# A change to a kernel

A Trainium2 kernel in raw Bass. Each change is traced through the code before it is run; then its result is given, and at the end why.

## The inputs

The reference program's inputs, by name, type and shape:

~~~text
x: float32 [64, 64, 256]
ctx_1024: float32 [64, 256, 256]
L0_xattn_ln_gamma: float32 [256]
L0_xattn_ln_beta: float32 [256]
L0_xattn_w_q: float32 [256, 1024]
L0_xattn_w_kv: float32 [256, 2048]
L0_xattn_w_out: float32 [1024, 256]
L0_xattn_b_out: float32 [256]
L0_xattn_gate: float32 [1]
L0_attn_w_qkv: float32 [256, 768]
L0_attn_w_out: float32 [256, 256]
L0_attn_b_out: float32 [256]
L0_attn_void_q: float32 [1, 16, 1, 16]
L0_attn_void_k: float32 [1, 16, 1, 16]
L0_attn_void_v: float32 [1, 16, 1, 16]
L0_attn_attention_trace: float32 [16, 1, 1]
L0_attn_temperature_factor: float32 [16, 1, 1]
L0_ffn_controller: float32 [256, 16, 4]
L0_ffn_f1: float32 [256, 16, 4, 64]
L0_ffn_f2: float32 [16, 4, 64, 256]
L0_ffn_bias: float32 [16, 4, 64]
L1_xattn_wq: float32 [256, 256]
L1_xattn_wk: float32 [256, 256]
L1_xattn_wv: float32 [256, 256]
L1_xattn_wo: float32 [256, 256]
L1_xattn_rel_bias: float32 [32, 16]
L1_attn_W_Iq: float32 [256, 128]
L1_attn_W_Ik: float32 [256, 128]
L1_attn_W_Iw: float32 [256, 4]
L1_attn_gate_bias: float32 [4]
L1_attn_head_bias: float32 [16]
L1_attn_W_q: float32 [256, 256]
L1_attn_W_k: float32 [256, 256]
L1_attn_W_v: float32 [256, 256]
L1_attn_W_gv: float32 [256, 256]
L1_attn_W_go: float32 [256, 256]
L1_attn_W_o: float32 [256, 256]
L1_attn_variance_ema: float32 []
L1_ffn_CB: float32 [256, 256]
L1_ffn_SCB: float32 [256]
L1_ffn_bias: float32 [256]
~~~

## The kernel

This version passes the check below. Parts that the changes do not touch are left out, as marked.

~~~python
import numpy as np
from contextlib import ExitStack
import concourse.bass as bass
from concourse import mybir
from concourse.alu_op_type import AluOpType as ALU
F32 = mybir.dt.float32
ACT = mybir.ActivationFunctionType
AX = mybir.AxisListType.X
P = 128
D = 256
DH = D // P
SQ = 64
SK = 256
BPR = P // SQ
KT = SK // P
CT = BPR * KT
# ... lines 17 to 21 left out
HS = 32
J = P // HS
T = H // J
EPS = 1e-5
IH = 4
SINK = 4
K_BASE, K_MIN = 128, 32
DROPS = SQ - K_MIN
BUCKETS, MAX_DISTANCE = 32, 128
SPAN = SQ + SK
LEAST = -88.0
TINY = float(np.finfo(np.float32).tiny)
DROPPED = -4.0
BARRED_BELOW = -3.5
NE = 16
ES = 4
EX = NE * ES
EP = EX // 2
F = 64
GR = P // NE
CR = 8
G = CR * GR
GP = G // 2
class Event:
    def __init__(self, sem, per, head):
        self.sem, self.per, self.head = sem, per, head
    def at(self, r, k):
        return r * self.per + (k + self.head)
# ... lines 50 to 56 stand in the diff
    out_rows = out.rearrange("b s d -> (b s) d")
    ctx_rows = ctx.rearrange("b s d -> (b s) d")
    CHUNKS = ROUNDS // CR
    x_after_b = nc.dram_tensor("x_after_b", (B * SQ, D), F32, kind="Internal").ap()
    x_after_a = nc.dram_tensor("x_after_a", (B * SQ, D), F32, kind="Internal").ap()
    stack = ExitStack()
    with stack:
        def sb(name, shape, where=stack):
            return where.enter_context(nc.sbuf_tensor(name, [P, *shape], F32))
        def sem(name):
            return stack.enter_context(nc.semaphore(name))
        events = {"pe": [], "dve": [], "act": [], "pool": [], "dma": []}
        def event_of(engine, head=1):
            def event(sem, per):
                events[engine].append(Event(sem, per, head))
                return events[engine][-1]
            return event
        pe_event, dve_event, act_event, pool_event = map(event_of, ("pe", "dve", "act", "pool"))
        dma_event = event_of("dma", 16)
        banks = stack.enter_context(nc.psum_tensor("banks", [P, 8, 512], F32))
        ident = sb("ident", [P])
        neg_half = sb("neg_half", [1])
        consts_loaded = sem("consts_loaded")
        zeros_set = sem("zeros_set")
        wq2 = sb("wq2", [DH, T, J, HS])
        wk2 = sb("wk2", [DH, T, J, HS])
        wv2 = sb("wv2", [DH, D])
        wo2 = sb("wo2", [DH, D])
# ... lines 85 to 102 left out
        A = lambda name, shape: sb(name, shape, a_mem)
# ... lines 104 to 120 left out
        x_in = A("x_in", [D])
        x_res = A("x_res", [D])
        c_in = A("c_in", [CT, D])
# ... lines 124 to 135 left out
        cT = A("cT", [DH, CT * P])
        kT = A("kT", [IT, CT * P])
        v = A("v", [CT, INNER])
# ... lines 139 to 167 left out
        cc_in = C("cc_in", [CT, D])
        ccT = C("ccT", [DH, CT * P])
        k2T = C("k2T", [T, CT * P])
        v2 = C("v2", [CT, D])
# ... lines 172 to 354 left out
        a_x_loaded = dma_event(sem("a_x_loaded"), 16)
        a_ctx_loaded = dma_event(sem("a_ctx_loaded"), 16)
        a_x_stored = dma_event(sem("a_x_stored"), 16)
        a_ctx_used = pe_event(sem("a_ctx_used"), 1)
        a_x_copied = dve_event(sem("a_x_copied"), 1)
# ... lines 360 to 414 left out
        def _(sp):
# ... lines 416 to 422 left out
            def load_tokens(r):
                sp.dma_start(c_in[:, :, :], ctx_rows[bass.ts(r, CT * P), :].rearrange("(t p) d -> p t d", p=P))\
                  .then_inc(a_ctx_loaded.sem, 16)
                sp.dma_start(x_in[:, :], x_rows[bass.ts(r, P), :]).then_inc(a_x_loaded.sem, 16)
            load(ident[:, :], consts["ident"])
            load_tokens(0)
            halves = lambda w: w.rearrange("(h p) n -> p h n", p=P)
            load_a(wkv0[:, :, :], halves(L0x["w_kv"]))
            load_a(wq0[:, :, :], halves(L0x["w_q"]))
            load_a(g0[:, :], L0x["ln_gamma"].partition_broadcast(P))
            load_a(b0[:, :], L0x["ln_beta"].partition_broadcast(P))
            load_a(bo0[:, :], L0x["b_out"].partition_broadcast(P))
            load_a(gate0[:, :], L0x["gate"].partition_broadcast(P))
            load_a(wo0[:, :, :], halves(L0x["w_out"]))
            sp.wait_ge(a_pads_zeroed, 2)
            for h in range(DH):
                for qk in range(2):
                    load_a(wqk_pad[:, h, qk].rearrange("p t j c -> p (t j) c")[:, :, 0:HD],
                           halves(L0a["w_qkv"])[:, h, qk * D:(qk + 1) * D].rearrange("p (n c) -> p n c", c=HD))
            load_a(wv1[:, :, :], halves(L0a["w_qkv"])[:, :, 2 * D:3 * D])
            load_a(wo1[:, :, :], halves(L0a["w_out"]))
            load_a(bo1[:, :], L0a["b_out"].partition_broadcast(P))
            load_a(void_v[:, :], L0a["void_v"].rearrange("a h b c -> (a h b c)").partition_broadcast(P))
            for j in range(J):
                for t in range(T):
                    load_a(void_k[HS * j:HS * j + HD, t, j, t:t + 1],
                           L0a["void_k"][0, J * t + j, 0, :].rearrange("(c a) -> c a", a=1))
                for dst, src in ((trace, L0a["attention_trace"]), (tfac, L0a["temperature_factor"])):
# ... lines 451 to 456 stand in the diff
            rel_dram = nc.dram_tensor("rel_dram", (H, SPAN), F32, kind="Internal").ap()
            load(rel_bias_sb, L1x["rel_bias"], c_small_loaded)
            load(bucket_sb, consts["bucket_of_distance"], c_small_loaded)
            for j in range(J):
                load(head_gate[:, j, :], L1a["head_bias"].rearrange("(t j) -> j t", j=J)[j].partition_broadcast(P),
                     c_small_loaded, allow_slow_non_contiguous=True)
            load(avg_inv[:, :], L1a["variance_ema"].partition_broadcast(P), c_small_loaded)
            for h in range(DH):
                for pad, w in ((wq2, L1x["wq"]), (wk2, L1x["wk"])):
                    load_c(pad[:, h].rearrange("p t j c -> p (t j) c")[:, :, 0:HD],
                           halves(w)[:, h, :].rearrange("p (n c) -> p n c", c=HD))
            for dst, src in ((wv2, L1x["wv"]), (wo2, L1x["wo"]), (w_iw, L1a["W_Iw"]), (wv3, L1a["W_v"]), (wgv3, L1a["W_gv"]),
                             (wgo3, L1a["W_go"]), (wo3, L1a["W_o"])):
                load_c(dst[:, :, :], halves(src))
            for n, (wi, w) in enumerate(((L1a["W_Iq"], L1a["W_q"]), (L1a["W_Ik"], L1a["W_k"]))):
                load_c(w_index[:, :, n, :], halves(wi))
                load_c(w_qk3[:, :, n, :], halves(w))
            load_c(gate_bias[:, :], L1a["gate_bias"].partition_broadcast(P))
            for dst, name in ((rope_cos, "rope_cos"), (rope_sin, "rope_sin"), (causal, "causal"), (excluded, "excluded"),
                              (drop_below, "drop_below")):
                load_c(dst[:, :], consts[name])
            sp.wait_ge(rel_moved, 1)
            sp.dma_start(rel_dram, rel_row_sb).then_inc(rel_stored, 16)
            sp.wait_ge(rel_stored, 16)
            for q in range(SQ):
# ... lines 482 to 499 stand in the diff
                store_a(r)
# ... lines 501 to 510 stand in the diff
                load(dst, src, b_weights_loaded, **how)
            def load_xb(c, i):
                sp.dma_start(xb_in[:, i % 2, :], x_after_a[bass.ds(c * (CR * P) + i * P, P), :]).then_inc(xb_loaded[i % 2].sem, 16)
            load(controller[:, :, :], halves(ffn["controller"].rearrange("d t s -> d (t s)")), b_small_loaded)
            load(tie[:, :], consts["tie"].partition_broadcast(P), b_small_loaded)
            load(own_group[:, :], consts["own_group"], b_small_loaded)
            load_b(f1[:, :, :, :], ffn["f1"].rearrange("(h p) t s f -> p h (t s) f", p=P))
            for e in range(2):
                load_b(f2[e * F:(e + 1) * F, :, :],
                       ffn["f2"].rearrange("t (s e) f d -> e f (t s) d", e=2)[e])
                load_b(expert_bias[e * F:(e + 1) * F, :],
                       ffn["bias"].rearrange("t (s e) f -> e f (t s)", e=2)[e], allow_slow_non_contiguous=True)
            with sp.Fori(0, CHUNKS) as c:
                for i in range(CR):
                    if i >= 2:
                        sp.wait_ge(xnb_ready.sem, xnb_ready.at(c, i - 1))
                    elif i == 0:
                        sp.wait_ge(xnb_ready.sem, xnb_ready.at(c, 0))
                    load_xb(c, i)
                for i in range(CR):
                    rows = bass.ds(c * (CR * P) + i * P, P)
                    if i >= 2:
                        sp.wait_ge(xb_out_ready.sem, xb_out_ready.at(c, i - 1))
                    elif i == 0:
                        sp.wait_ge(logits_made.sem, logits_made.at(c, CR))
                    sp.dma_start(xb_res[:, i % 2, :], x_after_a[rows, :]).then_inc(xb_again[i % 2].sem, 16)
                    if i >= 1:
                        before = bass.ds(c * (CR * P) + (i - 1) * P, P)
                        sp.wait_ge(xb_out_ready.sem, xb_out_ready.at(c, i))
                        sp.dma_start(x_after_b[before, :], xb_out[:, (i - 1) % 2, :]).then_inc(xb_stored[(i - 1) % 2].sem, 16)
                sp.wait_ge(xb_out_ready.sem, xb_out_ready.at(c, CR))
# ... lines 542 to 551 stand in the diff
                  .then_inc(c_ctx_loaded.sem, 16)
                sp.dma_start(cx_in[:, :], x_after_b[bass.ts(r, P), :]).then_inc(c_x_loaded.sem, 16)
            def load_c_next(r):
                sp.wait_ge(c_ctx_used.sem, c_ctx_used.at(r - 1, 1))
                sp.wait_ge(c_x_copied.sem, c_x_copied.at(r - 1, 1))
                load_tokens_c(r)
            def store_c(r):
                sp.wait_ge(c_out_ready.sem, c_out_ready.at(r, 1))
                sp.dma_start(out_rows[bass.ts(r, P), :], cx_out[:, :]).then_inc(c_x_stored.sem, 16)
            load_tokens_c(0)
            load(cb[:, :, :], halves(L1f["CB"]), cb_loaded)
            load(cb_scale[:, :], L1f["SCB"].partition_broadcast(P), cb_loaded)
            load(cb_bias[:, :], L1f["bias"].partition_broadcast(P), cb_loaded)
            load_c_next(1)
            with sp.Fori(0, ROUNDS - 2) as r:
                load_c_next(r + 2)
                store_c(r)
            store_c(ROUNDS - 2)
            store_c(ROUNDS - 1)
            sp.wait_ge(c_x_stored.sem, c_x_stored.at(ROUNDS, 0))
        @block.gpsimd
        def _(pool):
            for event in events["pool"]:
                pool.sem_inc(event.sem, event.head)
            pool.memset(wqk_pad[:, :, :, :, :, :], 0.0)
            pool.memset(void_k[:, :, :, :], 0.0).then_inc(a_pads_zeroed, 1)
            pool.memset(wq2[:, :, :, :, :], 0.0)
            pool.memset(wk2[:, :, :, :, :], 0.0).then_inc(a_pads_zeroed, 1)
            pool.memset(neg_half[:, :], -0.5).then_inc(zeros_set, 1)
            pool.wait_ge(zeros_set, 1)
            def cross_a(r):
                for k in range(2):
                    pool.wait_ge(var_ready.sem, var_ready.at(r, k + 1))
                    pool.tensor_tensor(rstd[:, :], var_eps[:, :], neg_half[:, :], ALU.pow).then_inc(rstd_ready.sem, 1)
            def self_a(r):
                pool.wait_ge(var1_ready.sem, var1_ready.at(r, 1))
                pool.tensor_tensor(rstd1[:, :], var_eps1[:, :], neg_half[:, :], ALU.pow).then_inc(rstd1_ready.sem, 1)
            cross_a(0)
            with pool.Fori(0, ROUNDS - 1) as r:
# ... lines 591 to 605 stand in the diff
            def cross_c(r):
                pool.wait_ge(var2_ready.sem, var2_ready.at(r, 1))
                pool.tensor_tensor(rstd2[:, :], var_eps2[:, :], neg_half[:, :], ALU.pow).then_inc(rstd2_ready.sem, 1)
            def head_c(r):
                pool.wait_ge(var3_ready.sem, var3_ready.at(r, 1))
                pool.tensor_tensor(c_rstd[:, :], c_var_eps[:, :], neg_half[:, :], ALU.pow).then_inc(rstd3_ready.sem, 1)
            def tail_c(r):
                pool.wait_ge(c_var_ready.sem, c_var_ready.at(r, 1))
                pool.tensor_tensor(c_rstd[:, :], c_var_eps[:, :], neg_half[:, :], ALU.pow).then_inc(c_rstd_ready.sem, 1)
            cross_c(0)
            head_c(0)
            with pool.Fori(0, ROUNDS - 1) as r:
                cross_c(r + 1)
                head_c(r + 1)
                tail_c(r)
            tail_c(ROUNDS - 1)
        @block.tensor
        def _(pe):
            for event in events["pe"]:
                pe.sem_inc(event.sem, event.head)
            def round_a(r, attend, ahead, context_ahead):
                counts = {"left": 0, "right": 0, "act": 0, "dve": 0}
                if not ahead:
                    counts.update(left=-1, right=-1)
                sides = {"left": (left, left_made, left_moved, r + 1), "right": (right, right_made, right_moved, r + 1),
                         "act": (for_act, act_made, act_moved, r), "dve": (for_dve, dve_made, dve_moved, r)}
                def fill(side, make):
                    bank, made, moved, n = sides[side]
# ... lines 634 to 653 left out
                def context(n):
                    pe.wait_ge(a_ctx_loaded.sem, a_ctx_loaded.at(n, 16))
                    for h, side in enumerate(("left", "right")):
                        def make(bank):
                            for t in range(CT):
                                last = pe.transpose(bank[:, tile(t)], c_in[:, t, tile(h)], ident[:, :])
# ... lines 660 to 664 left out
                    pe.nop().then_inc(a_ctx_used.sem, 1)
# ... lines 666 to 789 left out
                    pe.wait_ge(o1_ready.sem, o1_ready.at(r, 1))
                    fill("act", transposes(o1n, DH))
                def own_projection():
                    moved("act")
                    fill("dve", products([(slice(0, D), lambda h: o1T[:, h, :], lambda h: wo1[:, h, :])]))
                if not attend:
                    pe.sem_inc(right_made.sem, 1)
                    counts["right"] += 1
                    context(0)
                heads()
                steps = ((ahead, lambda: values(0, "left")), (attend, rows), (ahead, lambda: values(1, "left")),
                         (attend, projection), (ahead, lambda: values(2, "left")), (ahead, lambda: values(3, "right")),
                         (attend, own_x), (ahead, lambda: values(4, "left")), (attend, own_queries_keys),
                         (ahead, lambda: values(5, "right")), (attend, own_values), (attend, own_scores),
                         (ahead, lambda: values(6, "left")), (ahead, lambda: values(7, "right")), (attend, own_probs),
                         (ahead, normal_x), (attend, own_outputs), (ahead, queries), (attend, own_rows),
                         (context_ahead, lambda: context(r + 2)), (attend, own_projection))
                for wanted, step in steps:
                    if wanted:
                        step()
                check_counts(counts, attend, ahead, context_ahead)
            pe.wait_ge(c_small_loaded, 16 * (3 + J))
            pe.matmul(rel_ps, rel_bias_sb, bucket_sb, start=True, stop=True).then_inc(rel_made, 1)
            pe.wait_ge(rel_moved, 1)
            pe.wait_ge(consts_loaded, 16)
            pe.wait_ge(a_weights_loaded, n_a_weights[0])
            round_a(-1, False, True, True)
            with pe.Fori(0, ROUNDS - 2) as r:
# ... lines 818 to 825 stand in the diff
                    pe.wait_ge(xnb_ready.sem, xnb_ready.at(c, i + 1))
                    pe.wait_ge(xnbT_ready.sem, xnbT_ready.at(c, i))
                    for h in range(DH):
                        last = pe.transpose(xnbT_ps[:, h * P:(h + 1) * P], xnb[:, i, h * P:(h + 1) * P], ident[:, :])
                    last.then_inc(xnbT_made.sem, 1)
                    pe.wait_ge(permT_ready.sem, permT_ready.at(c, i))
                    pe.wait_ge(xnbT_ready.sem, xnbT_ready.at(c, i + 1))
                    for h in range(DH):
                        last = pe.matmul(logits_ps[0:EX, :], controller[:, h, :], xnbT[:, i % 2, h, :],
                                         start=h == 0, stop=h == DH - 1)
                    last.then_inc(logits_made.sem, 1)
                def token_rows(i):
                    pe.wait_ge(perm_ready.sem, perm_ready.at(c, i))
                    pe.wait_ge(permT_ready.sem, permT_ready.at(c, i + 1))
                    pe.transpose(perm_ps, permT[:, i % 2, :], ident[:, :]).then_inc(perm_made.sem, 1)
                def select(i):
                    pe.wait_ge(sel_ready.sem, sel_ready.at(c, i))
                    pe.wait_ge(perm_ready.sem, perm_ready.at(c, i + 1))
                    for h in range(DH):
                        last = pe.matmul(sel_ps[:, h, :], xnb[:, i, h * P:(h + 1) * P],
                                         perm[:, i % 2].rearrange("p g e -> p (g e)"), start=True, stop=True)
                    last.then_inc(sel_made.sem, 1)
                    pe.wait_ge(expertsT_ready.sem, expertsT_ready.at(c, i))
                    for j in range(J):
                        last = pe.transpose(expertsT_ps[:, j * P:(j + 1) * P],
                                            perm[:, i % 2, 2 * j:2 * j + 2].rearrange("p g e -> p (g e)"), ident[:, :])
                    last.then_inc(expertsT_made.sem, 1)
                pe.wait_ge(xb_out_ready.sem, xb_out_ready.at(c, 0))
# ... lines 854 to 879 left out
                        for m in range(8):
                            ep = 8 * q + m
                            last = pe.matmul(banks[:, 2 + 2 * e + n % 2, m * G:(m + 1) * G],
                                             f2[e * F:(e + 1) * F, ep, h * P:(h + 1) * P],
                                             innerT[e * F:(e + 1) * F, ep, :], start=True, stop=True)
                        last.then_inc(interT_made.sem, 1)
                pe.wait_ge(even_moved.sem, even_moved.at(c, DH * 4))
                pe.wait_ge(odd_moved.sem, odd_moved.at(c, DH * 4))
                for n in range(GP // 2):
                    if n >= 2:
                        moved = (inter_act, inter_dve)[n % 2]
                        pe.wait_ge(moved.sem, moved.at(c, n // 2))
                    for m in range(2):
                        g = 2 * (2 * n + m)
                        for h in range(DH):
                            k = m * DH + h
                            last = pe.transpose(banks[:, 6 + n % 2, k * P:(k + 1) * P],
                                                interT[:, h, g:g + 2, :].rearrange("p g e -> p (g e)"), ident[:, :])
                    last.then_inc(inter_made.sem, 1)
                pe.wait_ge(inter_act.sem, inter_act.at(c, GP // 4))
                pe.wait_ge(inter_dve.sem, inter_dve.at(c, GP // 4))
                for i in range(CR):
                    if i >= 2:
                        pe.wait_ge(xb_out_ready.sem, xb_out_ready.at(c, i - 1))
                    for j in range(J):
                        last = pe.matmul(banks[:, i % 2, 0:D], expertsT[:, i, j, :], inter[:, J * i + j, :],
                                         start=j == 0, stop=j == J - 1)
                    last.then_inc(moe_made.sem, 1)
# ... lines 908 to 915 stand in the diff
            def round_c(r, cross, own):
                sides = {"left": (left, c_left_made, {"act": c_left_moved}, r + 1),
                         "right": (right, c_right_made, {"act": c_right_moved}, r + 1),
                         "head_left": (left, head_left_made, {"act": head_left_moved}, r + 1),
                         "head_right": (right, head_right_made, {"dve": head_right_moved}, r + 1),
                         "tail": (tail_bank, tail_made, {"act": tail_act_moved, "dve": tail_dve_moved}, r)}
                movers = {"left": "act", "right": "act", "head_left": "act", "head_right": "dve", "tail": "dve"}
                counts = {(side, by): 0 for side in sides for by in sides[side][2]}
                def moved(side):
                    event = sides[side][2][movers[side]]
                    pe.wait_ge(event.sem, event.at(sides[side][3], counts[side, movers[side]]))
                def fill(side, make, by="act"):
                    moved(side)
                    movers[side] = by
                    counts[side, by] += 1
                    make(sides[side][0]).then_inc(sides[side][1].sem, 1)
                def transposes(src, n, base=0):
                    def make(bank):
                        for t in range(n):
                            last = pe.transpose(bank[:, t * P:(t + 1) * P], src[:, (base + t) * P:(base + t + 1) * P], ident[:, :])
                        return last
                    return make
                def product(lhs, rhs, cols):
                    def make(bank):
                        for h in range(DH):
                            last = pe.matmul(bank[:, cols], lhs(h), rhs(h), start=h == 0, stop=h == DH - 1)
                        return last
                    return make
# ... lines 944 to 949 left out
                def context():
# ... lines 951 to 953 left out
                    for h, side in enumerate(("left", "right")):
                        def make(bank):
                            for t in range(CT):
# ... lines 957 to 962 left out
                def keys(ts):
                    if ts[0] == 0:
                        moved("left")
                        moved("right")
                    for t in ts:
                        fill(("left", "right")[t % 2], product(lambda h: wk2[:, h, t].rearrange("p j c -> p (j c)"),
                                                               lambda h: ccT[:, h, :], slice(0, CT * P)))
# ... lines 970 to 1142 left out
            with pe.Fori(0, ROUNDS - 1) as r:
                round_c(r, True, True)
            round_c(ROUNDS - 1, False, True)
        @block.scalar
        def _(act):
# ... lines 1148 to 1192 left out
                    move("act", o1T[:, :, :], two, DH)
                if not attend:
                    context()
                for i in range(IT):
                    if attend:
                        exponentials(i)
                    if ahead:
                        keys(i)
                steps = ((ahead, lambda: values(0)), (attend, lambda: move("left", oT[:, 0:4, :], parts=4)),
                         (ahead, lambda: values(1)), (ahead, lambda: values(2)), (attend, own_x),
                         (ahead, lambda: values(4)), (attend, own_queries), (attend, own_values),
                         (ahead, lambda: values(6)), (attend, own_exp), (attend, own_probs),
                         (ahead, lambda: move("left", xnT[:, :, :], two, DH)),
                         (ahead, lambda: move("left", qT[:, 0:4, :], parts=4, scale=D0 ** -0.5)),
                         (attend, own_rows), (context_ahead, context))
                for wanted, step in steps:
                    if wanted:
                        step()
                check_counts(counts, attend, ahead, context_ahead)
            act.wait_ge(rel_made, 1)
            act.activation(rel_row_sb, rel_ps[:, 0:SPAN], ACT.Copy).then_inc(rel_moved, 1)
            act.wait_ge(a_weights_loaded, n_a_weights[0])
            act.wait_ge(c_head_clamped, 1)
            act.activation(head_gate[:, :, :], head_gate[:, :, :], ACT.Exp, scale=-1.0).then_inc(c_head_exp, 1)
            act.activation(tanh_gate0[:, :], gate0[:, :], ACT.Tanh).then_inc(a_setup, 1)
            act.wait_ge(a_setup, 3)
            round_a(-1, False, True, True)
            with act.Fori(0, ROUNDS - 2) as r:
# ... lines 1221 to 1228 stand in the diff
            act.wait_ge(phase_a_done, 4)
            def chunk_b(c):
                act.wait_ge(inter_made.sem, inter_made.at(c, 0))
                for i in range(CR + 2):
                    if i < CR:
                        act.wait_ge(xnbT_made.sem, xnbT_made.at(c, i + 1))
                        if i >= 2:
                            act.wait_ge(logits_made.sem, logits_made.at(c, i - 1))
                        act.activation(xnbT[:, i % 2], xnbT_ps.rearrange("p (h n) -> p h n", h=DH), ACT.Copy)\
                           .then_inc(xnbT_ready.sem, 1)
                    if i >= 2:
                        act.wait_ge(sel_made.sem, sel_made.at(c, i - 1))
                        for h in range(DH):
                            last = act.activation(selT[:, h, :, (i - 2) * GR:(i - 1) * GR],
                                                  sel_ps[:, h, :].rearrange("p (g e) -> p e g", g=GR), ACT.Copy)
                        last.then_inc(sel_ready.sem, 1)
                by_pair = interT.rearrange("p h g (n e) -> p h e n g", e=2)
                for n in range(DH * 4):
                    h, q = n // 4, n % 4
                    act.wait_ge(interT_made.sem, interT_made.at(c, 2 * n + 1))
                    act.activation(by_pair[:, h, 0, 8 * q:8 * q + 8], banks[:, 2 + n % 2, :].rearrange("p (n g) -> p n g", g=G),
                                   ACT.Copy).then_inc(even_moved.sem, 1)
                for n in range(0, GP // 2, 2):
                    act.wait_ge(inter_made.sem, inter_made.at(c, n + 1))
                    act.activation(inter[:, 2 * n:2 * n + 2, :].rearrange("p a b -> p (a b)"), banks[:, 6, :], ACT.Copy)\
# ... lines 1254 to 1261 stand in the diff
            def round_c(r, cross, own):
                sides = {"left": (left, c_left_made, c_left_moved, r + 1), "right": (right, c_right_made, c_right_moved, r + 1),
                         "head_left": (left, head_left_made, head_left_moved, r + 1),
                         "tail": (tail_bank, tail_made, tail_act_moved, r)}
                counts = {side: 0 for side in sides}
                two = slice(0, DH * P)
                def made(side, skip=0):
                    _, event, _, n = sides[side]
                    counts[side] += 1 + skip
                    act.wait_ge(event.sem, event.at(n, counts[side]))
                def move(side, dst, cols=slice(0, 512), parts=None, func=ACT.Copy, skip=0, **how):
                    made(side, skip)
                    src = sides[side][0][:, cols]
                    if parts:
                        src = src.rearrange("p (h n) -> p h n", h=parts)
                    act.activation(dst, src, func, **how).then_inc(sides[side][2].sem, 1)
                def context():
                    move("left", ccT[:, 0, :])
                    move("right", ccT[:, 1, :])
                def keys(ts):
                    if ts[0] == 0:
                        act.wait_ge(s2_made.sem, s2_made.at(r + 1, 0))
                        act.wait_ge(o2_made.sem, o2_made.at(r + 1, 0))
                    for t in ts:
                        move(("left", "right")[t % 2], k2T[:, t, :])
                def values(n):
                    move(("left", "right")[n], v2[:, 2 * n:2 * n + 2, :], parts=2)
                def queries():
# ... lines 1290 to 1363 left out
            with act.Fori(0, ROUNDS - 1) as r:
                round_c(r, True, True)
            round_c(ROUNDS - 1, False, True)
        @block.vector
        def _(dve):
# ... lines 1369 to 1386 left out
            def round_a(r, attend, ahead, context_ahead):
# ... lines 1388 to 1419 left out
                def normal_x():
                    dve.wait_ge(a_x_loaded.sem, a_x_loaded.at(r + 1, 16))
                    dve.tensor_copy(x_res[:, :], x_in[:, :]).then_inc(a_x_copied.sem, 1)
                    dve.wait_ge(a_x_copied.sem, a_x_copied.at(r + 1, 1))
# ... lines 1424 to 1491 left out
                    dve.wait_ge(o1_made.sem, o1_made.at(r, 1))
                    for n in range(2):
                        last = dve.tensor_tensor(pair(o1[:, :], n), pair(o1[:, :], n), pair(o1_ps[:, n, :], n), ALU.add)
                    then(last, "own")
                    dve.tensor_tensor(per_head(o1n[:, :]), per_head(o1[:, :]), by_jt(m1[:, :]), ALU.mult)\
                       .then_inc(o1_ready.sem, 1)
                def own_result():
                    made("dve")
                    moved("dve", dve.tensor_tensor(o1[:, :], for_dve[:, 0:D], bo1[:, :], ALU.add))
                    dve.wait_ge(a_x_stored.sem, a_x_stored.at(r, 0))
                    dve.tensor_tensor(x_out[:, :], o1[:, :], x_mid[:, :], ALU.add).then_inc(x_out_ready.sem, 1)
                    dve.wait_ge(x_out_ready.sem, x_out_ready.at(r, 1))
                if not attend:
                    dve.sem_inc(right_moved.sem, 1)
                    counts["right"] += 1
                    context()
                steps_in_order = ((attend, heads), (attend, own_norm), (ahead, lambda: values(3)), (attend, own_keys),
                                  (ahead, lambda: values(5)), (ahead, normal_x), (attend, own_scores),
                                  (ahead, lambda: values(7)), (attend, own_sums), (attend, own_outputs),
                                  (ahead, queries), (context_ahead, context), (attend, own_result))
                for wanted, step in steps_in_order:
                    if wanted:
                        step()
                check_counts(counts, attend, ahead, context_ahead)
                assert steps == {"cross": dve_step.per * ahead, "own": dve1_step.per * attend}, steps
            round_a(-1, False, True, True)
            with dve.Fori(0, ROUNDS - 2) as r:
# ... lines 1519 to 1526 stand in the diff
            dve.wait_ge(b_small_loaded, 48)
            dve.memset(permT[:, :, :], 0.0).then_inc(b_pads_zeroed, 1)
            dve.wait_ge(b_pads_zeroed, 1)
            def chunk_b(c):
                steps = [0]
                def then(ins):
                    steps[0] += 1
                    ins.then_inc(b_step.sem, 1)
                    dve.wait_ge(b_step.sem, b_step.at(c, steps[0]))
                def norm(i):
                    loaded = xb_loaded[i % 2]
                    dve.wait_ge(loaded.sem, loaded.at(c, 16 * (i // 2 + 1)))
                    then(dve.bn_stats(b_stats[:, :], xb_in[:, i % 2, :]))
                    dve.tensor_copy(b_var_eps[:, :], b_stats[:, 0:1])
                    then(dve.bn_aggr(b_mean_var[:, :], b_stats[:, :]))
                    dve.tensor_scalar(b_var_eps[:, :], b_mean_var[:, 1:2], EPS, None, ALU.add).then_inc(b_var_ready.sem, 1)
                    dve.wait_ge(b_rstd_ready.sem, b_rstd_ready.at(c, i + 1))
                    dve.tensor_scalar(xnb[:, i, :], xb_in[:, i % 2, :], b_mean_var[:, 0:1], b_rstd[:, :],
                                      ALU.subtract, ALU.mult).then_inc(xnb_ready.sem, 1)
                    dve.wait_ge(xnb_ready.sem, xnb_ready.at(c, i + 1))
                def choose(i):
                    lg = logits[0:EX, :].rearrange("p (g t) -> p g t", t=NE)
                    dve.wait_ge(logits_made.sem, logits_made.at(c, i + 1))
                    then(dve.tensor_tensor(lg, logits_ps[0:EX, :].rearrange("p (g t) -> p g t", t=NE),
                                           bc(tie[0:EX, :], 1, GR), ALU.add))
                    then(dve.tensor_reduce(top[0:EX, :], lg, AX, ALU.max))
                    if i >= 2:
# ... lines 1554 to 1575 left out
                        own_groups(i - 1)
                    if i >= 2:
                        move_expertsT(i - 2)
                dve.wait_ge(b_weights_loaded, n_b_weights[0])
                for q in range(4):
                    tile = innerT[:, 8 * q:8 * q + 8, :]
                    dve.wait_ge(inner_made.sem, inner_made.at(c, q + 1))
                    dve.tensor_tensor(tile, banks[:, q % 2, :].rearrange("p (n g) -> p n g", g=G),
                                      bc(expert_bias[:, 8 * q:8 * q + 8], 2, G), ALU.add).then_inc(inner_read.sem, 1)
                    dve.wait_ge(inner_read.sem, inner_read.at(c, q + 1))
                    dve.tensor_scalar(tile, tile, 0.0, None, ALU.max).then_inc(inner_ready.sem, 1)
                by_pair = interT.rearrange("p h g (n e) -> p h e n g", e=2)
                for n in range(DH * 4):
                    h, q = n // 4, n % 4
                    dve.wait_ge(interT_made.sem, interT_made.at(c, 2 * n + 2))
                    dve.tensor_copy(by_pair[:, h, 1, 8 * q:8 * q + 8], banks[:, 4 + n % 2, :].rearrange("p (n g) -> p n g", g=G))\
                       .then_inc(odd_moved.sem, 1)
                for n in range(1, GP // 2, 2):
                    dve.wait_ge(inter_made.sem, inter_made.at(c, n + 1))
                    dve.tensor_copy(inter[:, 2 * n:2 * n + 2, :].rearrange("p a b -> p (a b)"), banks[:, 7, :])\
                       .then_inc(inter_dve.sem, 1)
                for i in range(CR):
                    again, stored = xb_again[i % 2], xb_stored[i % 2]
                    dve.wait_ge(again.sem, again.at(c, 16 * (i // 2 + 1)))
                    dve.wait_ge(stored.sem, stored.at(c, 16 * (i // 2)))
                    dve.wait_ge(moe_made.sem, moe_made.at(c, i + 1))
                    dve.tensor_tensor(xb_out[:, i % 2, :], banks[:, i % 2, 0:D], xb_res[:, i % 2, :], ALU.add)\
                       .then_inc(xb_out_ready.sem, 1)
# ... lines 1604 to 1611 stand in the diff
            dve.wait_ge(c_head_exp, 1)
            dve.wait_ge(cb_loaded, 48)
            dve.wait_ge(c_weights_loaded, n_c_weights[0])
            dve.tensor_scalar(head_gate[:, :, :], head_gate[:, :, :], 1.0, None, ALU.add).then_inc(c_setup, 1)
            dve.tensor_scalar(avg_inv[:, :], avg_inv[:, :], 1e-6, None, ALU.max).then_inc(c_setup, 1)
            dve.tensor_scalar(cb_scale[:, :], cb_scale[:, :], 1.0 / 127.0, None, ALU.mult).then_inc(c_setup, 1)
            dve.wait_ge(c_setup, 3)
            dve.reciprocal(head_gate[:, :, :], head_gate[:, :, :]).then_inc(c_setup, 1)
            dve.reciprocal(avg_inv[:, :], avg_inv[:, :]).then_inc(c_setup, 1)
            dve.wait_ge(c_setup, 5)
            dve.wait_ge(c_pads_zeroed, 1)
            def round_c(r, cross, own):
                steps, own_norms = {"cross": 0, "own": 0}, [0]
                def then(ins, who="own"):
                    event, n = (c2_step, r + 1) if who == "cross" else (c_step, r)
                    steps[who] += 1
                    ins.then_inc(event.sem, 1)
                    dve.wait_ge(event.sem, event.at(n, steps[who]))
                def carry():
                    dve.tensor_copy(carrier[:, :], ident[:, 0:1])
                def normal_x():
                    dve.wait_ge(c_x_loaded.sem, c_x_loaded.at(r + 1, 16))
                    dve.tensor_copy(cx_res[:, :], cx_in[:, :]).then_inc(c_x_copied.sem, 1)
                    dve.wait_ge(c_x_copied.sem, c_x_copied.at(r + 1, 1))
                    then(dve.bn_stats(stats2[:, :], cx_res[:, :]), "cross")
                    dve.tensor_copy(var_eps2[:, :], stats2[:, 0:1])
                    then(dve.bn_aggr(mean_var2[:, :], stats2[:, :]), "cross")
                    dve.tensor_scalar(var_eps2[:, :], mean_var2[:, 1:2], EPS, None, ALU.add).then_inc(var2_ready.sem, 1)
# ... lines 1640 to 1792 left out
            with dve.Fori(0, ROUNDS - 1) as r:
                round_c(r, True, True)
            round_c(ROUNDS - 1, False, True)
_GROUPS = {
    "L0x": ("L0_xattn_", ["ln_gamma", "ln_beta", "w_q", "w_kv", "w_out", "b_out", "gate"]),
    "L0a": ("L0_attn_", ["w_qkv", "w_out", "b_out", "void_k", "void_v", "attention_trace", "temperature_factor"]),
    "ffn": ("L0_ffn_", ["controller", "f1", "f2", "bias"]),
    "L1x": ("L1_xattn_", ["wq", "wk", "wv", "wo", "rel_bias"]),
    "L1a": ("L1_attn_", ["W_Iq", "W_Ik", "W_Iw", "gate_bias", "head_bias", "W_q", "W_k", "W_v", "W_gv", "W_go", "W_o",
                         "variance_ema"]),
    "L1f": ("L1_ffn_", ["CB", "SCB", "bias"]),
# ... lines 1804 to 1839 left out
def kernel(**inputs):
# ... lines 1841 to 1844 left out
    def tensor(name, a):
        arrays[name] = np.ascontiguousarray(a)
        return nc.dram_tensor(name, a.shape, F32, kind="ExternalInput").ap()
# ... lines 1848 to 1851 left out
    ctx = tensor("in_ctx_1024", np.asarray(inputs["ctx_1024"]))
    out = nc.dram_tensor("out", x.shape, F32, kind="ExternalOutput").ap()
    perceiver_kernel(nc, x, ctx, *groups, constants, out)
    return run_bass_kernel_spmd(nc, [arrays], core_ids=[0]).results[0]["out"]
~~~

## The check

Each version is built for the chip and then run in the instruction-level simulator with its race detector on. The run must end, and the outputs must be finite and agree with the reference within bounds. A version can fail by a data race, a semaphore race, a deadlock, NaN or inf, wrong values, a read of memory that it has not written, or a refusal by the build. The simulator fills memory that was never written with NaN and refuses most reads of bytes that still belong to an earlier tile. The race detector takes semaphore waits and drains, with what follows from them, as order. Queue order serves between TensorE's matmuls and transposes, except in the row-tile case below; on another engine it does not order a compute instruction's write after an earlier compute instruction's read, whatever the distance. It also counts as data races, when nothing orders them, two engines on one PSUM bank and 32-partition quadrant, reads included; two matmuls from different row tiles of one tiling mode into one bank and quadrant; and two Pool instructions in which different Q7 cores both read or both write the same 16 partitions, the cores being counted from each operand's start partition. A wait on an engine's compute instruction covers its earlier compute instructions. Most reads of SBUF or PSUM bytes last written under another tensor's name are refused, padding included.

## Change 1, to the kernel above

~~~diff
--- before.py
+++ after.py
@@ -50,7 +50,7 @@
 def bc(ap, axis, n):
     v = ap.unsqueeze(axis)
     return v.to_broadcast([*v.shape[:axis], n, *v.shape[axis + 1:]])
-def perceiver_kernel(nc, x, ctx, L0x, L0a, ffn, L1x, L1a, L1f, consts, out, debug=None):
+def perceiver_kernel(nc, x, ctx, L0x, L0a, ffn, L1x, L1a, L1f, consts, out):
     B = x.shape[0]
     ROUNDS = B // BPR
     x_rows = x.rearrange("b s d -> (b s) d")
@@ -451,6 +451,15 @@
                     load_a(dst[HS * j:HS * j + HS, :],
                            src.rearrange("(t j) a b -> j (t a b)", j=J)[j].partition_broadcast(HS),
                            allow_slow_non_contiguous=True)
+            def load_a_context(r):
+                sp.wait_ge(a_ctx_used.sem, a_ctx_used.at(r - 1, 1))
+                sp.dma_start(c_in[:, :, :], ctx_rows[bass.ts(r, CT * P), :].rearrange("(t p) d -> p t d", p=P))\
+                  .then_inc(a_ctx_loaded.sem, 16)
+            def load_a_x(r):
+                sp.wait_ge(a_x_copied.sem, a_x_copied.at(r - 1, 1))
+                sp.dma_start(x_in[:, :], x_rows[bass.ts(r, P), :]).then_inc(a_x_loaded.sem, 16)
+            load_a_context(1)
+            load_a_x(1)
             def load_c(dst, src, **how):
                 n_c_weights[0] += 16
                 load(dst, src, c_weights_loaded, **how)
@@ -482,18 +491,9 @@
                 for b in range(BPR):
                     load_c(rel[b * SQ + q:b * SQ + q + 1, :, :],
                            rel_dram[:, SQ - 1 - q:SQ - 1 - q + SK].rearrange("(a h) s -> a h s", a=1))
-            def load_a_context(r):
-                sp.wait_ge(a_ctx_used.sem, a_ctx_used.at(r - 1, 1))
-                sp.dma_start(c_in[:, :, :], ctx_rows[bass.ts(r, CT * P), :].rearrange("(t p) d -> p t d", p=P))\
-                  .then_inc(a_ctx_loaded.sem, 16)
-            def load_a_x(r):
-                sp.wait_ge(a_x_copied.sem, a_x_copied.at(r - 1, 1))
-                sp.dma_start(x_in[:, :], x_rows[bass.ts(r, P), :]).then_inc(a_x_loaded.sem, 16)
             def store_a(r):
                 sp.wait_ge(x_out_ready.sem, x_out_ready.at(r, 1))
                 sp.dma_start(x_after_a[bass.ts(r, P), :], x_out[:, :]).then_inc(a_x_stored.sem, 16)
-            load_a_context(1)
-            load_a_x(1)
             with sp.Fori(0, ROUNDS - 2) as r:
                 load_a_context(r + 2)
                 load_a_x(r + 2)
@@ -501,10 +501,6 @@
             store_a(ROUNDS - 2)
             store_a(ROUNDS - 1)
             sp.wait_ge(a_x_stored.sem, a_x_stored.at(ROUNDS, 0))
-            if debug == "a":
-                sp.dma_start(out_rows, x_after_a).then_inc(a_x_stored.sem, 16)
-                sp.wait_ge(a_x_stored.sem, a_x_stored.at(ROUNDS, 16))
-                return
             sp.wait_ge(phase_a_done, 4)
             def load_b(dst, src, **how):
                 n_b_weights[0] += 16
@@ -542,10 +538,6 @@
                 sp.dma_start(x_after_b[rows, :], xb_out[:, (CR - 1) % 2, :]).then_inc(xb_stored[(CR - 1) % 2].sem, 16)
             for stored in xb_stored:
                 sp.wait_ge(stored.sem, stored.at(CHUNKS, 0))
-            if debug == "b":
-                sp.dma_start(out_rows, x_after_b).then_inc(a_x_stored.sem, 16)
-                sp.wait_ge(a_x_stored.sem, a_x_stored.at(ROUNDS, 16))
-                return
             sp.wait_ge(phase_b_done, 4)
             def load_tokens_c(r):
                 sp.dma_start(cc_in[:, :, :], ctx_rows[bass.ts(r, CT * P), :].rearrange("(t p) d -> p t d", p=P))\
@@ -591,15 +583,11 @@
                 self_a(r)
                 cross_a(r + 1)
             self_a(ROUNDS - 1)
-            if debug == "a":
-                return
             pool.engine_nop().then_inc(phase_a_done, 1)
             with pool.Fori(0, CHUNKS) as c:
                 for i in range(CR):
                     pool.wait_ge(b_var_ready.sem, b_var_ready.at(c, i + 1))
                     pool.tensor_tensor(b_rstd[:, :], b_var_eps[:, :], neg_half[:, :], ALU.pow).then_inc(b_rstd_ready.sem, 1)
-            if debug == "b":
-                return
             pool.engine_nop().then_inc(phase_b_done, 1)
             pool.wait_ge(phase_b_done, 4)
             pool.memset(qk_pad[:, :, :, :, :], 0.0).then_inc(c_pads_zeroed, 1)
@@ -818,8 +806,6 @@
                 round_a(r, True, True, True)
             round_a(ROUNDS - 2, True, True, False)
             round_a(ROUNDS - 1, True, False, False)
-            if debug == "a":
-                return
             pe.nop().then_inc(phase_a_done, 1)
             def chunk_b(c):
                 def logits_of(i):
@@ -908,8 +894,6 @@
             pe.wait_ge(b_small_loaded, 48)
             with pe.Fori(0, CHUNKS) as c:
                 chunk_b(c)
-            if debug == "b":
-                return
             pe.wait_ge(moe_made.sem, moe_made.at(CHUNKS, 0))
             pe.nop().then_inc(phase_b_done, 1)
             pe.wait_ge(phase_b_done, 4)
@@ -1221,8 +1205,6 @@
                 round_a(r, True, True, True)
             round_a(ROUNDS - 2, True, True, False)
             round_a(ROUNDS - 1, True, False, False)
-            if debug == "a":
-                return
             act.wait_ge(left_moved.sem, left_moved.at(ROUNDS, 0))
             act.wait_ge(act_moved.sem, act_moved.at(ROUNDS, 0))
             act.nop().then_inc(phase_a_done, 1)
@@ -1254,8 +1236,6 @@
                        .then_inc(inter_act.sem, 1)
             with act.Fori(0, CHUNKS) as c:
                 chunk_b(c)
-            if debug == "b":
-                return
             act.wait_ge(inter_act.sem, inter_act.at(CHUNKS, 0))
             act.nop().then_inc(phase_b_done, 1)
             act.wait_ge(phase_b_done, 4)
@@ -1519,8 +1499,6 @@
                 round_a(r, True, True, True)
             round_a(ROUNDS - 2, True, True, False)
             round_a(ROUNDS - 1, True, False, False)
-            if debug == "a":
-                return
             dve.wait_ge(x_out_ready.sem, x_out_ready.at(ROUNDS, 0))
             dve.engine_nop().then_inc(phase_a_done, 1)
             dve.wait_ge(phase_a_done, 4)
@@ -1604,8 +1582,6 @@
                 assert steps[0] == b_step.per
             with dve.Fori(0, CHUNKS) as c:
                 chunk_b(c)
-            if debug == "b":
-                return
             dve.wait_ge(xb_out_ready.sem, xb_out_ready.at(CHUNKS, 0))
             dve.engine_nop().then_inc(phase_b_done, 1)
             dve.wait_ge(phase_b_done, 4)
~~~

### Trace

1. The hunks in order.
 - Signature: the `debug` parameter is removed.
 - SP, after the last `load_a`: the definitions of `load_a_context` and `load_a_x`, and the calls `load_a_context(1)` and `load_a_x(1)`, now stand before `def load_c`. They touch `c_in`, `x_in`, `a_ctx_used`, `a_ctx_loaded`, `a_x_copied` and `a_x_loaded`.
 - SP, after the `rel` loads: the same definitions and calls are removed. `store_a` and the loop stay.
 - SP: two `debug` blocks (for "a" and "b") are removed, each with a copy to `out_rows`.
 - Pool: two early returns are removed.
 - PE: two early returns are removed.
 - ACT: two early returns are removed.
 - DVE: two early returns are removed.

2. The signature. The printed call is `perceiver_kernel(nc, x, ctx, *groups, constants, out)`, which passes no `debug`. The default was `None`, so no `if debug ==` body was emitted in this path. Could a removed block take a needed increment with it? The SP blocks held `.then_inc(a_x_stored.sem, 16)` and a wait on `a_x_stored.at(ROUNDS, 16)`, both only under `debug`. With `None` neither existed. The returns on the other four engines likewise emitted nothing. These hunks leave the instruction streams as they were.

3. Names in the moved definitions. `load_a_context` uses `sp`, `a_ctx_used`, `c_in`, `ctx_rows`, `CT`, `P` and `a_ctx_loaded`. `load_a_x` uses `a_x_copied`, `x_in`, `x_rows` and `a_x_loaded`. All but `sp`, the block's own parameter, are defined before the SP block. The loop still calls both after their definition, so Python name resolution is sound. No operand shape changes.

4. The new SP order, from the `load_a` tail on:
 - wait `a_ctx_used.at(0, 1)`, then the DMA into `c_in`;
 - wait `a_x_copied.at(0, 1)`, then the DMA into `x_in`;
 - the loads that raise `c_small_loaded`: `rel_bias_sb`, `bucket_sb`, J of `head_gate`, and `avg_inv`;
 - the `load_c` group;
 - `sp.wait_ge(rel_moved, 1)` and the rest.
 Two blocking waits therefore now stand in front of every `c_small_loaded` load.

5. The value of the first wait. `a_ctx_used = pe_event(sem("a_ctx_used"), 1)` has `per` 1 and `head` 1. `at(0, 1)` is 0 * 1 + (1 + 1) = 2. PE's opening loop `for event in events["pe"]: pe.sem_inc(event.sem, event.head)` brings it to 1. The second unit comes from `pe.nop().then_inc(a_ctx_used.sem, 1)` at the end of `context(n)`, first reached as `context(0)` under `if not attend` in `round_a(-1, False, True, True)`.

6. Can PE reach `context(0)` while SP stands at that wait? PE's main stream starts with
 `pe.wait_ge(c_small_loaded, 16 * (3 + J))`, then `pe.matmul(rel_ps, rel_bias_sb, bucket_sb, ...)`, then `pe.wait_ge(rel_moved, 1)`, `pe.wait_ge(consts_loaded, 16)`, `pe.wait_ge(a_weights_loaded, n_a_weights[0])`, and only then `round_a(-1, False, True, True)`.
 J is P // HS = 128 // 32 = 4, so the first wait needs 16 * 7 = 112.

7. Who raises `c_small_loaded`? The printed loads are `rel_bias_sb` (1), `bucket_sb` (1), four `head_gate` loads and `avg_inv` (1), which is 7 loads of 16, or 112. That matches the wait exactly, so all seven are required. All seven are written in the SP block after the two moved calls. The body of `load` is left out, but it is a helper of that block, called in stream order with the semaphore as its argument. The exact count of 112 leaves no room for another source.

8. Following the two engines by hand. SP issues `ident`, `load_tokens(0)` and the `load_a` transfers. It also passes `sp.wait_ge(a_pads_zeroed, 2)`, because Pool's two memset increments depend on nothing from PE. SP then stops at `a_ctx_used >= 2`, where the value is 1. PE has done its head increments and stops at `c_small_loaded >= 112`, where the value is 0, since none of the seven loads is issued. SP needs PE's `context(0)`, and PE needs SP's later loads. Neither can move.

9. Could anything else break the cycle? PE executes its stream in program order, and the Trainium skill says TensorE reorders only weight loads ahead of in-flight matmuls. The nop of `context(0)` is behind an unmet wait and cannot fire. A DMA is not issued before an earlier wait on its issuing sequencer passes: the skill's DMA page puts any semaphore wait on the issuing sequencer before dispatch. The cycle closes on every schedule.

10. The other engines confirm the standstill. ACT's `act.wait_ge(rel_made, 1)` needs the PE matmul of step 6, so `rel_moved` stays 0. DVE's `round_a(-1, ...)` needs PE's products, or at the latest cannot feed PE past its first wait. None of them increments `a_ctx_used` or `c_small_loaded` in the printed lines.

11. The second moved wait. `a_x_copied` has `per` 1 and `head` 1, so `at(0, 1)` is 2. The unit comes from DVE's `normal_x` in round -1, which copies `x_in` after `a_x_loaded.at(0, 16)`. In `round_a(-1, ...)` the DVE first runs `context()` and the `values` steps, which consume banks filled by PE. So this wait also depends on PE being past `c_small_loaded`, and it would block SP by itself even without the first.

12. Would the moved DMAs race if they ran? `c_in` is rewritten only after `a_ctx_used` shows the transposes of `context(0)` issued ahead of it. That is the same guard with the same number as before the move. `x_in` is rewritten only after the DVE copy has completed. The move adds no new unguarded access. The in-flight work before the stop is the head increments, the Pool memsets and the initial loads, whose order is unchanged.

13. Was the old order free of the cycle? There SP issued the seven small loads first, then waited on `rel_moved`. PE received 112 and ran the matmul, ACT set `rel_moved`, and PE went on to `context(0)`. By the time SP reached `load_a_context(1)`, nothing PE needed for `context(0)` was still unissued. The move puts PE's prerequisite behind PE's own product.

14. Weighing. The `debug` removals are inert, and the moved definitions are sound in names and values. The moved calls put `a_ctx_used >= 2` ahead of the loads that PE needs to reach 112 on `c_small_loaded`, and PE's wait stands ahead of the increment SP wants. This is certain on every schedule and comes before any compute result. No data race precedes it. The forecast is that the run stops with SP and PE waiting on each other.

Verdict before the run: it deadlocks (chance of passing: 2 in 100).

### Result

The version deadlocked.

~~~text
DeadlockException: Deadlock detected!
simulate(): machine quiescent with 18 timeline(s) still parked — deadlock:
  core 0 I-108: parked on SemWait { wait: SyncWait { sync_type: semaphore, id: 205, ant_name: Some("a_ctx_used"), wait_mode: sem_ge_imm, wait_value: Some(2), wait_reg: None }, receive_overhead_ns: 0 }
  core 0 I-3416: parked on SemWait { wait: SyncWait { sync_type: semaphore, id: 106, ant_name: Some("rel_made"), wait_mode: sem_ge_imm, wait_value: Some(1), wait_reg: None }, receive_overhead_ns: 8 }
  core 0 I-4210: parked on SemWait { wait: SyncWait { sync_type: semaphore, id: 103, ant_name: Some("c_small_loaded"), wait_mode: sem_ge_imm, wait_value: Some(112), wait_reg: None }, receive_overhead_ns: 7 }
  core 0 I-507: parked on SemWait { wait: SyncWait { sync_type: semaphore, id: 215, ant_name: Some("a_var_ready"), wait_mode: sem_ge_imm, wait_value: Some(2), wait_reg: None }, receive_overhead_ns: 35 }
[cut]
~~~

## Trying a fix

Steps 5 to 8 found it: I-108 is SP parked on a_ctx_used at 2, I-4210 is DVE on c_small_loaded at 112, the value at which PE stands too. One repair is to issue those loads first. Calling after the rel_stored wait also keeps rel_row_sb's store ordered before round 1's loads, yet precedes the rel row loads.

~~~diff
--- before.py
+++ after.py
@@ -459,6 +459,4 @@
                 sp.wait_ge(a_x_copied.sem, a_x_copied.at(r - 1, 1))
                 sp.dma_start(x_in[:, :], x_rows[bass.ts(r, P), :]).then_inc(a_x_loaded.sem, 16)
-            load_a_context(1)
-            load_a_x(1)
             def load_c(dst, src, **how):
                 n_c_weights[0] += 16
@@ -488,4 +486,6 @@
             sp.dma_start(rel_dram, rel_row_sb).then_inc(rel_stored, 16)
             sp.wait_ge(rel_stored, 16)
+            load_a_context(1)
+            load_a_x(1)
             for q in range(SQ):
                 for b in range(BPR):
~~~

All seven small loads now precede both waits, so PE can reach 112, ACT can raise rel_moved, and round -1 can supply a_ctx_used and a_x_copied without any rel row load. Counts and guards are unchanged. The remaining risk is a left-out wait in the prologue or round -1 that needs c_weights_loaded in full; the printed one stands only in phase C. A pass is likely. Chance of passing: 93 in 100.

The patched version passed the check.

The pass bears out the stream order: with the seven loads ahead of both waits, the cycle is gone. The patch cures it but orders more than needed: the round 1 loads stand behind the `load_c` transfers and `rel_stored`, and precede only the 128 `rel` row loads. A need to follow `rel_row_sb`'s store was a guess at left-out lines. Right after the `avg_inv` load is another place; the patched version was not run on a chip.

## Why change 1 failed

The deciding rule is the code's stream order together with the Trainium skill's DMA page: a semaphore wait is held on the issuing sequencer before dispatch, so no load written behind it is issued. Before the change, `load_a_context(1)` stood after every `c_small_loaded` load, and that order protected PE's first wait. On a chip the loads behind the wait would stay unissued too, and it would hang (not run).

The trace in hindsight. The forecast of a deadlock was right, and step 8 decided it on the counts of steps 5 to 7. Step 11 is inexact: in round -1 `context()` runs first, under `if not attend`, `steps_in_order` puts only `values(3)` and `values(5)` before `normal_x`, and `values(7)` comes after it; the dependence on PE holds all the same. The result confirms what step 10 says of ACT; what it says of DVE rested partly on left-out lines. Step 7 rested on the left-out body of `load`; the pass of the patched version fits the source that it names. Step 12 took the `pe.nop()` increment as a guard for `c_in`, while the Trainium skill's PSUM page says that an increment on a trailing nop is not a completion signal. The lines just before that nop are left out, and neither run singles this out.

To carry over. When a prefetch with a blocking wait is moved earlier in a DMA-issuing stream, list the loads that now stand behind it, and check whether the engine that must raise its semaphore first waits for any of them, directly or through another engine.
